# A change to a kernel

A Trainium2 kernel in Tile for eight cores. Each change is traced through the code before it is run; then its result is given, and at the end why.

## The inputs

From the reference program:

~~~python
kernel_name = 'mk_recurrent_d1_jaxref_r8_381217'
~~~

The reference program's inputs, by name, type and shape, before any split over the cores:

~~~text
L0_attn_x: bfloat16 [8, 256, 128]
L0_attn_wq: bfloat16 [1024, 128]
L0_attn_w_kv_down: bfloat16 [64, 128]
L0_attn_w_k_up: bfloat16 [1024, 64]
L0_attn_w_v_up: bfloat16 [1024, 64]
L0_attn_wo: bfloat16 [128, 1024]
L0_ffn_gate_w: bfloat16 [128, 8]
L0_ffn_gate_b: bfloat16 [8]
L0_ffn_w1: bfloat16 [8, 128, 512]
L0_ffn_b1: bfloat16 [8, 512]
L0_ffn_w2: bfloat16 [8, 512, 128]
L0_ffn_b2: bfloat16 [8, 128]
~~~

## The kernel

This version passes the check below.

~~~python
import numpy as np
import ml_dtypes
from concourse import mybir, bass
F = mybir.dt.float32
B = mybir.dt.bfloat16
U32 = mybir.dt.uint32
I32 = mybir.dt.int32
A = mybir.ActivationFunctionType
O = mybir.AluOpType
E = 7
POOL_E = (1, 3, 5)
ORDER = """
fill:t fill:t fill:t fill:t fill:t fill:t fill:t fill:t fill:t fill:t fill:t fill:t fill:t fill:t fill:t fill:t bn0:v
TxT:t misc:g bn1:v sgw:t fill:t fill:t ag0:v exT:s fill:t sg:v ag1:v fill:t fill:t vpe:v nmean:v lgt:t fill:t pow:g
fill:t lga1:v fill:t lga0:v Twk0:t Twd:t Twk1:t lgb0:v xn0:v ewd:s mx0:v Twq0:t xn1:v ewk00:s ix0:v lgb1:v ewk11:s
Txn1:t ewk10:v Txn0:t Twq1:t mx1:v exn1:s ewk01:v fill:t fill:t exn0:s fill:t ix1:v ewq11:s ewq00:v lat1:t lat0:t
esb:v lat2:t ewq01:s elat1:v fill:t es:v bes:t elat0:s kp11:t onef1:v ewq10:s ees:v kp10:t elat2:s kp01:t onef0:v
ke11:s nm5:v qp00:t oneh:v qp11:t xm5:g nm3:v ke10:s qp10:t xm2:v L171:t kc11:v qe11:s L170:t xm3:g L121:t nm1:v xm6:v
qe10:s L151:t L150:t ks10:g qc11:v qe00:s L130:t qs10:v two0:t ke01:s qc10:v L120:t L131:t qs00:v ks11:g two1:t qs11:v
qp01:t xm0:v kp00:t qe01:s ewo1:v L160:t xm1:g L101:t xm4:v ke00:s wvo1:t qs01:v ka11:g L141:t qc01:v ewvo1:s L111:t
ewo0:v L110:t L100:t ks01:v wvo0:t kc10:v kc00:g sc113:t kc01:v L140:t ka10:v sc112:t gelu0:s L161:t ewvo0:v ks00:g
sc110:t gelu1:s sc111:t ka01:v m2000:t table:s m2110:t qc00:v m2100:t ka00:v m2101:t m2102:t m2103:t m2001:t ex113:s
ym10:v m2002:t ex111:s m2003:t dm13:g m2111:t ex110:s m2112:t ym00:v sc002:t ex112:s sc003:t dm10:v sc001:t dm11:v
sc000:t dm12:g m2113:t m310:t ex003:s ym11:v m2010:t ex002:s m2011:t dm03:v m2012:t m311:t ex000:s dm02:v sc103:t
m2013:t th1:s ex001:s dm00:g sc102:t gg1:v av03:t ym01:v sc100:t dm01:g sc101:t rec03:v av00:t nrm03:v av02:t ex103:s
m300:t rec00:v rec02:v tra03:t nrm00:v ex102:s m301:t av01:t nrm02:v th0:s av13:t ex101:s rec01:v eat03:v av12:t
nrm01:v tra02:t ex100:s woo03:t gg0:v tra00:t tra01:t rec12:v eat02:v av11:t eat00:s rec13:v av10:t nrm12:v eat01:s
woo02:t nrm13:s rec11:v woo00:t rec10:v woo01:t nrm11:v tra12:t fina0:v tra11:t eat12:s nrm10:v tra13:t eat11:s
finb0:v woo12:t eat13:v tra10:t woo11:t eat10:v woo13:t woo10:t fina1:v finb1:v
"""
BANK = dict(kv.split("=") for kv in """
warm=7 xT=0 g=1 wk=0 wd=1 wq=2 xn=1 lat=3 lat2=1 es=0 k11=4 k10=5 k01=3 q00=2 q11=1 q10=0 h1=4 h0=6 wo=0 q01=3 k00=2
wvo1=7 wvo0=0 s110=7 s111=2 s112=3 s113=1 y00=6 y11=0 y10=4 s000=2 s001=4 s002=1 s003=5 y1=3 y01=6 s100=1 s101=0
s102=5 s103=7 av03=2 av00=4 av02=6 y0=3 at0=2 av01=7 av13=4 av12=5 o0=6 av11=7 av10=1 at1=5 o1=6
""".split())
def input_shard_spec():
    return {"L0_attn_x": (("core_a", "core_b", "hbm"), None, None)}
def _tables():
    order = np.array([2 * y + c for c in range(2) for y in range(16)])
    inv = 1.0 / 10000.0 ** (np.arange(0, 64, 2, dtype=np.float32) / 64.0)
    fr = (np.arange(256, dtype=np.float32)[:, None] * inv[None, :].astype(np.float32)).T[order]
    cos = np.tile(np.cos(fr), (4, 1))
    sin = np.tile(np.sin(fr), (4, 1))
    return np.concatenate([cos, sin, -sin], axis=1).astype(np.float32)
def kernel(tc, ins, outs):
    nc = tc.nc
    bf = ml_dtypes.bfloat16
    out = outs[0]
    x = ins["L0_attn_x"][0]
    wq, wkd, wku, wvu, wo = (ins["L0_attn_" + n] for n in ("wq", "w_kv_down", "w_k_up", "w_v_up", "wo"))
    gw, gb, w1, b1, w2, b2 = (ins["L0_ffn_" + n] for n in ("gate_w", "gate_b", "w1", "b1", "w2", "b2"))
    trig_d = nc.inline_tensor(_tables().astype(bf), name="trig")
    small = np.zeros((128, 16), np.float32)
    small[:, 0:8] = np.arange(8)[None, :]
    small[0:8, 8] = np.arange(8)
    small_d = nc.inline_tensor(small, name="small")
    with tc.sbuf_pool(name="sb", bufs=1) as sb, tc.psum_pool(name="pm", bufs=1) as pm, tc.manual_schedule():
        def T(shape, dt, name):
            return sb.tile(shape, dt, name=name)
        R = {}
        def op(name):
            def reg(fn):
                R[name] = fn
                return fn
            return reg
        psum = {}
        def P(name, dt=F):
            if name not in psum:
                psum[name] = pm.tile([128, 512 if dt == F else 1024], dt, name="p_" + name, tag="b" + BANK[name])
            return psum[name]
        def evac(e, dst, src):
            if e == "s":
                nc.scalar.activation(dst, src, A.Copy)
            else:
                nc.vector.tensor_copy(dst, src)
        ones = T([128, 256], B, "ones")
        nc.vector.memset(ones[:], 1.0)
        warm = T([128, 1], F, "warm")
        nc.scalar.activation(warm[:], ones[:, 0:1], A.Gelu)
        ident = T([128, 128], B, "ident")
        nc.gpsimd.affine_select(ident[:], ones[:, 0:128], pattern=[[1, 128]], base=0, channel_multiplier=-1,
                                compare_op=O.is_equal, fill=0.0)
        mhalf = T([128, 2], F, "mhalf")
        nc.gpsimd.memset(mhalf[:], -0.5)
        wvbd = T([128, 8, 128], B, "wvbd")
        nc.vector.memset(wvbd[:], 0.0)
        tri = T([128, 128], B, "tri")
        xt = T([128, 2, 128], B, "xt")
        nc.sync.dma_start(out=xt[:], in_=x.rearrange("(t p) d -> p t d", p=128))
        wku_n = T([128, 8, 64], B, "wku_n")
        nc.scalar.dma_start(out=wku_n[:].rearrange("p (i c) l -> p i c l", c=2), in_=wku.rearrange("(i p c) l -> p i c l", i=4, c=2))
        gw_s = T([128, 8], B, "gw_s")
        nc.sync.dma_start(out=gw_s[:], in_=gw[:, :])
        wq_n = T([128, 8, 128], B, "wq_n")
        nc.scalar.dma_start(out=wq_n[:].rearrange("p (i c) d -> p i c d", c=2), in_=wq.rearrange("(i p c) d -> p i c d", i=4, c=2))
        wkd_n = T([64, 128], B, "wkd_n")
        nc.sync.dma_start(out=wkd_n[:], in_=wkd[:, :])
        gb_s = T([128, 8], B, "gb_s")
        nc.gpsimd.dma_start(out=gb_s[:], in_=gb.rearrange("(o e) -> o e", o=1).broadcast_to([128, 8]))
        small_s = T([128, 16], F, "small_s")
        nc.gpsimd.dma_start(out=small_s[:], in_=small_d[:, :])
        trig = T([128, 3, 256], B, "trig")
        nc.sync.dma_start(out=trig[:], in_=trig_d[:, :].rearrange("p (a t) -> p a t", a=3))
        w1_s = [T([128, n, 512], B, f"w1_{o}") for o, n in ((0, 2), (2, 3), (5, 2))]
        for w, (o, n) in zip(w1_s, ((0, 2), (2, 3), (5, 2))):
            nc.sync.dma_start(out=w[:], in_=w1[1 + o:1 + o + n].rearrange("e d h -> d e h"))
        b1_s = T([8, 512], B, "b1_s")
        nc.gpsimd.dma_start(out=b1_s[:], in_=b1[:, :])
        wo_n = T([128, 8, 128], B, "wo_n")
        nc.sync.dma_start(out=wo_n[:], in_=wo.rearrange("o (c d) -> o c d", d=128))
        wv4 = wvu.rearrange("(c two d) l -> two d c l", two=2, d=64)
        nc.sync.dma_start(out=wvbd[0:64, :, 0:64], in_=wv4[0])
        nc.sync.dma_start(out=wvbd[64:128, :, 64:128], in_=wv4[1])
        b2_s = T([8, 128], B, "b2_s")
        nc.sync.dma_start(out=b2_s[:], in_=b2[:, :])
        w2_s = [T([128, n, 4, 128], B, f"w2_{o}") for o, n in ((0, 4), (4, 3))]
        for w, (o, n) in zip(w2_s, ((0, 4), (4, 3))):
            nc.sync.dma_start(out=w[:], in_=w2[1 + o:1 + o + n].rearrange("e (p c) d -> p e c d", c=4))
        iota8 = small_s[:, 0:8]
        iotap = small_s[0:8, 8:9]
        lat1 = T([128, 2, 65], B, "lat1")
        pw = P("warm")
        @op("fill")
        def _(e):
            nc.tensor.matmul(pw[:, 0:128], lhsT=ones[:, 0:128], rhs=ones[:, 0:128], start=True, stop=True)
        st = T([128, 2, 6], F, "st")
        mv = T([128, 2, 2], F, "mv")
        rstd = T([128, 2], F, "rstd")
        vpe = T([128, 2], F, "vpe")
        nmean = T([128, 2], F, "nmean")
        xT = T([128, 2, 128], B, "xT")
        xn = T([128, 2, 128], B, "xn")
        xnT = T([128, 2, 128], B, "xnT")
        xnT2 = xnT[:].rearrange("p a b -> p (a b)")
        sg = T([128, 8], F, "sg")
        lg0 = T([128, 2, 8], F, "lg0")
        lg = T([128, 2, 8], F, "lg")
        latT = T([64, 2, 128], B, "latT")
        for t in range(2):
            op(f"bn{t}")(lambda e, t=t: nc.vector.bn_stats(st[:, t, :], xt[:, t, :]))
            op(f"ag{t}")(lambda e, t=t: nc.vector.bn_aggr(mv[:, t, :], st[:, t, :]))
            op(f"xn{t}")(lambda e, t=t: nc.vector.tensor_scalar(xn[:, t, :], xt[:, t, :], mv[:, t, 0:1], rstd[:, t:t + 1], op0=O.subtract, op1=O.mult))
            op(f"Txn{t}")(lambda e, t=t: nc.tensor.transpose(P("xn", B)[:, t * 128:(t + 1) * 128], xn[:, t, :], ident[:]))
            op(f"exn{t}")(lambda e, t=t: evac(e, xnT[:, t, :], P("xn", B)[:, t * 128:(t + 1) * 128]))
            op(f"lat{t}")(lambda e, t=t: nc.tensor.matmul(P("lat")[0:64, t * 128:(t + 1) * 128], lhsT=wdT[:], rhs=xnT[:, t, :], start=True, stop=True))
            op(f"elat{t}")(lambda e, t=t: evac(e, latT[:, t, :], P("lat")[0:64, t * 128:(t + 1) * 128]))
            op(f"lga{t}")(lambda e, t=t: nc.vector.scalar_tensor_tensor(lg0[:, t, :], sg[:], nmean[:, t:t + 1], P("g")[:, t * 8:t * 8 + 8], op0=O.mult, op1=O.add))
            op(f"lgb{t}")(lambda e, t=t: nc.vector.scalar_tensor_tensor(lg[:, t, :], lg0[:, t, :], rstd[:, t:t + 1], gb_s[:], op0=O.mult, op1=O.add))
        op("vpe")(lambda e: nc.vector.tensor_scalar(vpe[:], mv[:, :, 1], 1e-5, None, op0=O.add))
        op("pow")(lambda e: nc.gpsimd.tensor_tensor(rstd[:], vpe[:], mhalf[:], op=O.pow))
        op("nmean")(lambda e: nc.vector.tensor_scalar(nmean[:], mv[:, :, 0], -1.0, None, op0=O.mult))
        @op("misc")
        def _(e):
            nc.gpsimd.memset(lat1[:], 1.0)
            nc.gpsimd.affine_select(tri[:], ones[:, 0:128], pattern=[[1, 128]], base=0, channel_multiplier=-1,
                                    compare_op=O.is_ge, fill=0.0)
        @op("TxT")
        def _(e):
            for t in range(2):
                nc.tensor.transpose(P("xT", B)[:, t * 128:(t + 1) * 128], xt[:, t, :], ident[:])
        op("exT")(lambda e: evac(e, xT[:].rearrange("p a b -> p (a b)"), P("xT", B)[:, 0:256]))
        op("sgw")(lambda e: nc.tensor.matmul(P("g")[:, 16:24], lhsT=ones[:, 0:128], rhs=gw_s[:], start=True, stop=True))
        @op("lgt")
        def _(e):
            for t in range(2):
                nc.tensor.matmul(P("g")[:, t * 8:t * 8 + 8], lhsT=xT[:, t, :], rhs=gw_s[:], start=True, stop=True)
        op("sg")(lambda e: nc.vector.tensor_copy(sg[:], P("g")[:, 16:24]))
        wkT = T([64, 4, 2, 4, 2, 16], B, "wkT")
        wqT = T([128, 4, 2, 4, 2, 16], B, "wqT")
        wdT = T([128, 64], B, "wdT")
        op("Twd")(lambda e: nc.tensor.transpose(P("wd", B)[:, 0:64], wkd_n[:], ident[0:64, 0:64]))
        op("ewd")(lambda e: evac(e, wdT[:], P("wd", B)[:, 0:64]))
        for n, w, dst, rows in (("wk", wku_n, wkT, 64), ("wq", wq_n, wqT, 128)):
            def Tw(e, n, w, rows, hh):
                for c in range(4 * hh, 4 * hh + 4):
                    nc.tensor.transpose(P(n, B)[0:rows, c * 128:(c + 1) * 128], w[:, c, :], ident[:])
            def ew(e, n, dst, rows, a, c):
                v = P(n, B)[0:rows, :].rearrange("d (i c g a y) -> d g a i c y", i=4, c=2, g=4, a=2)
                evac(e, dst[:, :, a, :, c], v[:, :, a, :, c])
            for hh in range(2):
                op(f"T{n}{hh}")(lambda e, n=n, w=w, rows=rows, hh=hh: Tw(e, n, w, rows, hh))
            for a in range(2):
                for c in range(2):
                    op(f"e{n}{a}{c}")(lambda e, n=n, dst=dst, rows=rows, a=a, c=c: ew(e, n, dst, rows, a, c))
        @op("lat2")
        def _(e):
            for t in range(2):
                nc.tensor.matmul(P("lat2")[:, t * 64:(t + 1) * 64], lhsT=xnT[:, t, :], rhs=wdT[:], start=True, stop=True)
        op("elat2")(lambda e: evac(e, lat1[:, :, 0:64], P("lat2")[:, 0:128].rearrange("p (t l) -> p t l", t=2)))
        mx = T([128, 2, 8], F, "mx")
        ix = T([128, 2, 8], U32, "ix")
        es = T([128, 2], F, "es")
        esb = T([128, 2], B, "esb")
        onef = T([128, 2, 8], F, "onef")
        esbc = T([128, 256], B, "esbc")
        xmT = T([128, E, 256], B, "xmT")
        nmask = T([128, E, 256], B, "nmask")
        onehT = T([8, 2, 128], B, "onehT")
        onehT2 = onehT[:].rearrange("p a b -> p (a b)")
        for t in range(2):
            op(f"mx{t}")(lambda e, t=t: nc.vector.max(mx[:, t, :], lg[:, t, :]))
            op(f"ix{t}")(lambda e, t=t: nc.vector.max_index(ix[:, t, :], mx[:, t, :], lg[:, t, :]))
            op(f"onef{t}")(lambda e, t=t: nc.vector.tensor_scalar(onef[:, t, :], iota8, es[:, t:t + 1], None, op0=O.is_equal))
        op("esb")(lambda e: nc.vector.tensor_tensor(esb[:], ix[:, :, 0], ix[:, :, 1], op=O.max))
        op("es")(lambda e: nc.vector.tensor_copy(es[:], esb[:]))
        @op("bes")
        def _(e):
            for t in range(2):
                nc.tensor.matmul(P("es")[:, t * 128:(t + 1) * 128], lhsT=esb[:, t:t + 1].to_broadcast([128, 128]), rhs=ident[:], start=True, stop=True)
        op("ees")(lambda e: evac(e, esbc[:], P("es")[:, 0:256]))
        op("oneh")(lambda e: nc.vector.tensor_scalar(onehT2, esbc[0:8, :], iotap, None, op0=O.is_equal))
        for x_ in range(E):
            if x_ in POOL_E:
                op(f"nm{x_}")(lambda e, x_=x_: nc.vector.tensor_scalar(nmask[:, x_], esbc[:], float(x_ + 1), None, op0=O.is_equal))
                op(f"xm{x_}")(lambda e, x_=x_: nc.gpsimd.tensor_tensor(xmT[:, x_, :], nmask[:, x_], xnT2, op=O.mult))
            else:
                op(f"xm{x_}")(lambda e, x_=x_: nc.vector.scalar_tensor_tensor(xmT[:, x_, :], esbc[:], float(x_ + 1), xnT2, op0=O.is_equal, op1=O.mult))
        qr, kr, qc, qs, kc, ks, kk = ([T([128, 4, 2, 128], B, f"{n}{t}") for t in range(2)]
                                      for n in ("qr", "kr", "qc", "qs", "kc", "ks", "kk"))
        eng = {"v": nc.vector, "g": nc.gpsimd}
        for n, w, src, r, c, s in (("q", wqT, xnT, qr, qc, qs), ("k", wkT, latT, kr, kc, ks)):
            for t in range(2):
                for gg in range(2):
                    def proj(e, n=n, w=w, src=src, t=t, gg=gg):
                        p = P(f"{n}{t}{gg}")
                        for g2 in range(2):
                            for a in range(2):
                                nc.tensor.matmul(p[:, (g2 * 2 + a) * 128:(g2 * 2 + a + 1) * 128],
                                                 lhsT=w[:, gg * 2 + g2, a].rearrange("d i c y -> d (i c y)"), rhs=src[:, t, :], start=True, stop=True)
                    def pev(e, n=n, r=r, t=t, gg=gg):
                        evac(e, r[t][:, 2 * gg:2 * gg + 2].rearrange("p g a t -> p (g a t)"), P(f"{n}{t}{gg}")[:])
                    def rc(e, r=r, c=c, t=t, gg=gg):
                        cosb = trig[:, 0, t * 128:(t + 1) * 128]
                        eng[e].tensor_tensor(c[t][:, 2 * gg:2 * gg + 2].rearrange("p g a t -> p (g a) t"),
                                             r[t][:, 2 * gg:2 * gg + 2].rearrange("p g a t -> p (g a) t"),
                                             cosb.unsqueeze(1).to_broadcast([128, 4, 128]), op=O.mult)
                    def rs(e, r=r, s=s, t=t, gg=gg):
                        sinb = trig[:, 1:3, t * 128:(t + 1) * 128]
                        eng[e].tensor_tensor(s[t][:, 2 * gg:2 * gg + 2], r[t][:, 2 * gg:2 * gg + 2],
                                             sinb.unsqueeze(1).to_broadcast([128, 2, 2, 128]), op=O.mult)
                    op(f"{n}p{t}{gg}")(proj)
                    op(f"{n}e{t}{gg}")(pev)
                    op(f"{n}c{t}{gg}")(rc)
                    op(f"{n}s{t}{gg}")(rs)
                    if n == "k":
                        def ka(e, t=t, gg=gg):
                            g = slice(2 * gg, 2 * gg + 2)
                            for a in range(2):
                                eng[e].tensor_tensor(kk[t][:, g, a], kc[t][:, g, a], ks[t][:, g, 1 - a], op=O.add)
                        op(f"ka{t}{gg}")(ka)
        w1v = [w[:].rearrange("d e (p c) -> d e c p", c=4) for w in w1_s]
        w1e = [w1v[0][:, 0], w1v[0][:, 1], w1v[1][:, 0], w1v[1][:, 1], w1v[1][:, 2], w1v[2][:, 0], w1v[2][:, 1]]
        b1v = b1_s[:].rearrange("e (p c) -> e c p", c=4)
        hT = T([128, 4, 256], B, "hT")
        done1 = [0, 0]
        for hh in range(2):
            def l1(e, x_, hh):
                for j, c in enumerate((2 * hh, 2 * hh + 1)):
                    nc.tensor.matmul(P(f"h{hh}")[:, j * 256:(j + 1) * 256], lhsT=(w1e[x_] if x_ < E else b1v)[:, c, :],
                                     rhs=xmT[:, x_] if x_ < E else onehT2,
                                     start=(done1[hh] == 0 and j == 0), stop=(done1[hh] == E and j == 1))
                done1[hh] += 1
            for x_ in range(E + 1):
                op(f"L1{x_}{hh}")(lambda e, x_=x_, hh=hh: l1(e, x_, hh))
            op(f"gelu{hh}")(lambda e, hh=hh: nc.scalar.activation(hT[:, 2 * hh:2 * hh + 2, :].rearrange("p c t -> p (c t)"), P(f"h{hh}")[:], A.Gelu))
        op("table")(lambda e: nc.scalar.activation(warm[:], ones[:, 0:1], A.Exp))
        PT = {}
        for qb, kb in ((0, 0), (1, 0), (1, 1)):
            for g in range(4):
                def sc(e, qb=qb, kb=kb, g=g):
                    n = 0
                    for a in range(2):
                        for rhs in (qc[qb][:, g, a], qs[qb][:, g, 1 - a]):
                            for i in range(4):
                                nc.tensor.matmul(P(f"s{qb}{kb}{i}")[:, g * 128:(g + 1) * 128], lhsT=kk[kb][32 * i:32 * i + 32, g, a, :],
                                                 rhs=rhs[32 * i:32 * i + 32], start=(n == 0), stop=(n == 3),
                                                 tile_position=(32 * i, 0))
                            n += 1
                op(f"sc{qb}{kb}{g}")(sc)
            for i in range(4):
                PT[qb, kb, i] = T([128, 4, 128], B, f"e{qb}{kb}{i}")
                op(f"ex{qb}{kb}{i}")(lambda e, qb=qb, kb=kb, i=i: nc.scalar.activation(
                    PT[qb, kb, i][:].rearrange("p g q -> p (g q)"), P(f"s{qb}{kb}{i}")[:], A.Exp, scale=0.125))
                def dm(e, t):
                    if e == "v":
                        nc.vector.tensor_tensor(t[:], t[:], tri[:].unsqueeze(1).to_broadcast([128, 4, 128]), op=O.mult)
                    else:
                        nc.gpsimd.affine_select(t[:], t[:], pattern=[[0, 4], [1, 128]], base=0, channel_multiplier=-1,
                                                compare_op=O.is_ge, fill=0.0)
                if qb == kb:
                    op(f"dm{qb}{i}")(lambda e, t=PT[qb, kb, i]: dm(e, t))
        An = [T([128, 16, 64], B, f"An{t}") for t in range(2)]
        AT = [T([128, 8, 128], B, f"AT{t}") for t in range(2)]
        rl = [T([128, 16], F, f"rl{t}") for t in range(2)]
        woT = T([128, 8, 128], B, "woT")
        wvo = T([128, 8, 128], B, "wvo")
        gg_ = [T([128, 128], F, f"g{t}") for t in range(2)]
        tmp = [T([128, 128], F, f"tmp{t}") for t in range(2)]
        mine = [T([128, 128], B, f"mine{t}") for t in range(2)]
        every = [T([128, 8, 128], B, f"every{t}") for t in range(2)]
        for hh in range(2):
            def two(e, hh):
                for c in range(4 * hh, 4 * hh + 4):
                    nc.tensor.transpose(P("wo", B)[:, c * 128:(c + 1) * 128], wo_n[:, c, :], ident[:])
            def twvo(e, hh):
                for c in range(4):
                    nc.tensor.matmul(P(f"wvo{hh}")[:, c * 128:(c + 1) * 128], lhsT=wvbd[:, 4 * hh + c, :], rhs=woT[:, 4 * hh + c, :], start=True, stop=True)
            op(f"two{hh}")(lambda e, hh=hh: two(e, hh))
            op(f"ewo{hh}")(lambda e, hh=hh: evac(e, woT[:, 4 * hh:4 * hh + 4].rearrange("p c o -> p (c o)"), P("wo", B)[:, 512 * hh:512 * hh + 512]))
            op(f"wvo{hh}")(lambda e, hh=hh: twvo(e, hh))
            op(f"ewvo{hh}")(lambda e, hh=hh: evac(e, wvo[:, 4 * hh:4 * hh + 4].rearrange("p c o -> p (c o)"), P(f"wvo{hh}")[:]))
        done_s = {}
        def av(qb, i, sfx=""):
            p = P(f"av{qb}{i}{sfx}")[:, 0:260].rearrange("p (g l) -> p g l", g=4)
            for g in range(4):
                for kb in range(qb + 1):
                    nc.tensor.matmul(p[:, g, :], lhsT=PT[qb, kb, i][:, g, :], rhs=lat1[:, kb, :], start=(kb == 0), stop=(kb == qb))
        def rec(qb, i, sfx=""):
            p = P(f"av{qb}{i}{sfx}")[:, 0:260].rearrange("p (g l) -> p g l", g=4)
            nc.vector.reciprocal(rl[qb][:, 4 * i:4 * i + 4], p[:, :, 64])
        def nrm(qb, i, e, sfx=""):
            p = P(f"av{qb}{i}{sfx}")[:, 0:260].rearrange("p (g l) -> p g l", g=4)
            if e == "v":
                nc.vector.tensor_tensor(An[qb][:, 4 * i:4 * i + 4, :], p[:, :, 0:64],
                                        rl[qb][:, 4 * i:4 * i + 4].unsqueeze(2).to_broadcast([128, 4, 64]), op=O.mult)
            else:
                for g in range(4):
                    nc.scalar.activation(An[qb][:, 4 * i + g, :], p[:, g, 0:64], A.Copy, scale=rl[qb][:, 4 * i + g:4 * i + g + 1])
        def tra(qb, i, sfx=""):
            for c in (2 * i, 2 * i + 1):
                nc.tensor.transpose(P(f"at{qb}{sfx}", B)[:, c * 128:(c + 1) * 128], An[qb][:, 2 * c:2 * c + 2, :].rearrange("p h l -> p (h l)"), ident[:])
        def eat(qb, i, e, sfx=""):
            evac(e, AT[qb][:, 2 * i:2 * i + 2].rearrange("p c t -> p (c t)"), P(f"at{qb}{sfx}", B)[:, 256 * i:256 * i + 256])
        def woo(qb, i, sfx=""):
            k = f"o{qb}{sfx}"
            n = done_s.get(k, 0)
            for j, c in enumerate((2 * i, 2 * i + 1)):
                nc.tensor.matmul(P(k)[:, 0:128], lhsT=AT[qb][:, c, :], rhs=wvo[:, c, :], start=(n == 0 and j == 0), stop=(n == 3 and j == 1))
            done_s[k] = n + 1
        def fina(t, sfx=""):
            nc.vector.tensor_tensor(tmp[t][:], P(f"o{t}{sfx}")[:, 0:128], gg_[t][:], op=O.mult)
        for qb in range(2):
            for i in range(4):
                op(f"av{qb}{i}")(lambda e, qb=qb, i=i: av(qb, i))
                op(f"rec{qb}{i}")(lambda e, qb=qb, i=i: rec(qb, i))
                op(f"nrm{qb}{i}")(lambda e, qb=qb, i=i: nrm(qb, i, e))
                op(f"tra{qb}{i}")(lambda e, qb=qb, i=i: tra(qb, i))
                op(f"eat{qb}{i}")(lambda e, qb=qb, i=i: eat(qb, i, e))
                op(f"woo{qb}{i}")(lambda e, qb=qb, i=i: woo(qb, i))
            op(f"fina{qb}")(lambda e, qb=qb: fina(qb))
            op(f"finb{qb}")(lambda e, qb=qb: eng[e].tensor_tensor(mine[qb][:], tmp[qb][:], xt[:, qb, :], op=O.add))
        ym = [T([128, E, 128], B, f"ym{t}") for t in range(2)]
        th = [T([128, 128], F, f"th{t}") for t in range(2)]
        for t in range(2):
            for hh, (o, n) in enumerate(((0, 4), (4, 3))):
                def m2(e, t=t, hh=hh, c=0, n=n):
                    nc.tensor.matmul(P(f"y{t}{hh}")[:, 0:n * 128].rearrange("p (e o) -> p e o", e=n), lhsT=hT[:, c, t * 128:(t + 1) * 128],
                                     rhs=w2_s[hh][:, :, c, :], start=(c == 0), stop=(c == 3))
                for c in range(4):
                    op(f"m2{t}{hh}{c}")(lambda e, f=m2, c=c: f(e, c=c))
                op(f"ym{t}{hh}")(lambda e, t=t, hh=hh, o=o, n=n: nc.vector.tensor_tensor(
                    ym[t][:, o:o + n, :], P(f"y{t}{hh}")[:, 0:n * 128].rearrange("p (e o) -> p e o", e=n),
                    onef[:, t, 1 + o:1 + o + n].unsqueeze(2).to_broadcast([128, n, 128]), op=O.mult))
            def m3(e, t, hh):
                if hh == 0:
                    nc.tensor.matmul(P(f"y{t}")[:, 0:128], lhsT=onehT[:, t, :], rhs=b2_s[:], start=True, stop=False)
                for x_ in (range(4), range(4, E))[hh]:
                    nc.tensor.matmul(P(f"y{t}")[:, 0:128], lhsT=ident[:], rhs=ym[t][:, x_, :], start=False, stop=(x_ == E - 1))
            for hh in range(2):
                op(f"m3{t}{hh}")(lambda e, t=t, hh=hh: m3(e, t, hh))
            op(f"th{t}")(lambda e, t=t: nc.scalar.activation(th[t][:], P(f"y{t}")[:, 0:128], A.Tanh))
            op(f"gg{t}")(lambda e, t=t: nc.vector.scalar_tensor_tensor(gg_[t][:], th[t][:], 1.0, P(f"y{t}")[:, 0:128], op0=O.add, op1=O.mult))
        def guard(t):
            pass
        def send(t):
            with tc.collective(replica_groups=[list(range(8))], shared_outs=[every[t][:]], sems=1) as cc:
                (recv,) = cc.sems
                guard(t)
                cc.remote_dma_broadcast_einops(every[t][:], mine[t][:], remote_sem=recv, repeat="R p f -> S p R f")
                cc.wait_inc(recv, 16, acquire=[every[t][:]])
            nc.sync.dma_start(out=out[:, t * 128:(t + 1) * 128, :].rearrange("b p d -> p b d"), in_=every[t][:])
        for o in ORDER.split():
            name, e = o.split(":")
            R[name](e)
        send(0)
        send(1)
~~~

## The check

Each version is built for the chip and then run in the instruction-level simulator with its race detector on. The run must end, and the outputs must be finite and agree with the reference within bounds. A version can fail by a data race, a semaphore race, a deadlock, NaN or inf, wrong values, a read of memory that it has not written, or a refusal by the build. The simulator fills memory that was never written with NaN and refuses most reads of bytes that still belong to an earlier tile. Tile gives a tile its slot at its first write; tiles of one tag take their slots in the order in which the code first writes them, while other ready work may be reordered; a deadlock over slots is found when the kernel is built. The race detector takes semaphore waits and drains, with what follows from them, as order. Queue order serves between TensorE's matmuls and transposes, except in the row-tile case below; on another engine it does not order a compute instruction's write after an earlier compute instruction's read, whatever the distance. It also counts as data races, when nothing orders them, two engines on one PSUM bank and 32-partition quadrant, reads included; two matmuls from different row tiles of one tiling mode into one bank and quadrant; and two Pool instructions in which different Q7 cores both read or both write the same 16 partitions, the cores being counted from each operand's start partition. A wait on an engine's compute instruction covers its earlier compute instructions. Most reads of SBUF or PSUM bytes last written under another tensor's name are refused, padding included.

## Change 1, to the kernel above

~~~diff
--- before.py
+++ after.py
@@ -8,30 +8,30 @@
 A = mybir.ActivationFunctionType
 O = mybir.AluOpType
 E = 7
-POOL_E = (1, 3, 5)
+QADD = (1, 1)
 ORDER = """
 fill:t fill:t fill:t fill:t fill:t fill:t fill:t fill:t fill:t fill:t fill:t fill:t fill:t fill:t fill:t fill:t bn0:v
-TxT:t misc:g bn1:v sgw:t fill:t fill:t ag0:v exT:s fill:t sg:v ag1:v fill:t fill:t vpe:v nmean:v lgt:t fill:t pow:g
-fill:t lga1:v fill:t lga0:v Twk0:t Twd:t Twk1:t lgb0:v xn0:v ewd:s mx0:v Twq0:t xn1:v ewk00:s ix0:v lgb1:v ewk11:s
-Txn1:t ewk10:v Txn0:t Twq1:t mx1:v exn1:s ewk01:v fill:t fill:t exn0:s fill:t ix1:v ewq11:s ewq00:v lat1:t lat0:t
-esb:v lat2:t ewq01:s elat1:v fill:t es:v bes:t elat0:s kp11:t onef1:v ewq10:s ees:v kp10:t elat2:s kp01:t onef0:v
-ke11:s nm5:v qp00:t oneh:v qp11:t xm5:g nm3:v ke10:s qp10:t xm2:v L171:t kc11:v qe11:s L170:t xm3:g L121:t nm1:v xm6:v
-qe10:s L151:t L150:t ks10:g qc11:v qe00:s L130:t qs10:v two0:t ke01:s qc10:v L120:t L131:t qs00:v ks11:g two1:t qs11:v
-qp01:t xm0:v kp00:t qe01:s ewo1:v L160:t xm1:g L101:t xm4:v ke00:s wvo1:t qs01:v ka11:g L141:t qc01:v ewvo1:s L111:t
-ewo0:v L110:t L100:t ks01:v wvo0:t kc10:v kc00:g sc113:t kc01:v L140:t ka10:v sc112:t gelu0:s L161:t ewvo0:v ks00:g
-sc110:t gelu1:s sc111:t ka01:v m2000:t table:s m2110:t qc00:v m2100:t ka00:v m2101:t m2102:t m2103:t m2001:t ex113:s
-ym10:v m2002:t ex111:s m2003:t dm13:g m2111:t ex110:s m2112:t ym00:v sc002:t ex112:s sc003:t dm10:v sc001:t dm11:v
-sc000:t dm12:g m2113:t m310:t ex003:s ym11:v m2010:t ex002:s m2011:t dm03:v m2012:t m311:t ex000:s dm02:v sc103:t
-m2013:t th1:s ex001:s dm00:g sc102:t gg1:v av03:t ym01:v sc100:t dm01:g sc101:t rec03:v av00:t nrm03:v av02:t ex103:s
-m300:t rec00:v rec02:v tra03:t nrm00:v ex102:s m301:t av01:t nrm02:v th0:s av13:t ex101:s rec01:v eat03:v av12:t
-nrm01:v tra02:t ex100:s woo03:t gg0:v tra00:t tra01:t rec12:v eat02:v av11:t eat00:s rec13:v av10:t nrm12:v eat01:s
-woo02:t nrm13:s rec11:v woo00:t rec10:v woo01:t nrm11:v tra12:t fina0:v tra11:t eat12:s nrm10:v tra13:t eat11:s
-finb0:v woo12:t eat13:v tra10:t woo11:t eat10:v woo13:t woo10:t fina1:v finb1:v
+TxT:t misc:g bn1:v sgw:t fill:t fill:t ag0:v exT:s fill:t sg:v ag1:v fill:t fill:t nmean:v vpe:v lgt:t fill:t pow:g
+fill:t lga1:v Twk0:t lga0:v Twk1:t ewk01:v Twd:t fill:t ewk00:v fill:t ewk11:s xn0:v fill:t ewd:s fill:t lgb0:v
+ewk10:s Twq0:t lgb1:v mx0:v xn1:v Txn0:t mx1:v Twq1:t ix0:v ix1:v exn0:v Txn1:t esb:v fill:t ewq00:v ewq11:s lat0:t
+es:v bes:t exn1:s ewq10:v ewq01:s onef0:v two1:t elat0:v ees:s lat1:t onef1:v lat2:t qp10:t elat1:s nm3:v elat2:s
+qp00:t nm1:v nm6:v qe10:s kp1:t nm4:v nm0:v xm6:g kp0:t nm2:v qe00:s xm0:v qp01:t oneh:v two0:t xm2:g ke11:s ke01:v
+L110:t qe01:s L100:t kc11:v L1b:t ke10:s ks01:v qs00:g L111:t qs10:v L120:t ke00:s ks11:v L161:t ewo0:s nm5:v L131:t
+kc10:g ka11:v L130:t ewo1:s xm4:v wvo0:t ks00:v L121:t ewvo0:s L151:t qs01:v kc00:g qc00:v L150:t L141:t qc01:v L101:t
+kc01:v qa00:g L140:t qa01:v gelu1:s L160:t qp11:t ka01:v gelu0:s wvo1:t ks10:v sc003:t qe11:s qc10:g ka00:v m2110:t
+table:s m2100:t ka10:v m2111:t qc11:v sc000:t qs11:g sc001:t ewvo1:v m2000:t m2112:t m2113:t qa10:v sc002:t m2010:t
+ym11:v qa11:g m2011:t ex001:s m2012:t m2013:t ex003:s m2101:t dm01:v m2102:t ex002:s ym01:v m2001:t dm03:g av01:t
+ex000:s dm02:v sc112:t sc110:t rec01:v sc111:t dm00:v av02:t nrm01:s sc113:t m2002:t rec02:v m2103:t nrm02:v ex111:s
+m2003:t ym10:v av00:t ex113:s av03:t tra02:t rec00:v dm11:v ex110:s m310:t dm13:g rec03:v nrm00:v ex112:s tra01:t
+m311:t dm10:v tra00:t eat01:s nrm03:v dm12:g sc101:t th1:s sc100:t eat00:s ym00:v sc102:t sc103:t tra03:t ex100:s
+woo01:t gg1:v woo00:t eat02:v ex103:s m300:t woo02:t eat03:s av13:t ex101:s av10:t ex102:s rec13:v m301:t rec10:v
+av11:t nrm13:s nrm10:v av12:t rec11:v tra10:t nrm11:v th0:s woo03:t tra13:t rec12:v eat10:s gg0:v tra11:t nrm12:v
+eat13:s woo10:t fina0:v eat11:s tra12:t finb0:v woo13:t eat12:v woo11:t woo12:t fina1:v finb1:v
 """
 BANK = dict(kv.split("=") for kv in """
-warm=7 xT=0 g=1 wk=0 wd=1 wq=2 xn=1 lat=3 lat2=1 es=0 k11=4 k10=5 k01=3 q00=2 q11=1 q10=0 h1=4 h0=6 wo=0 q01=3 k00=2
-wvo1=7 wvo0=0 s110=7 s111=2 s112=3 s113=1 y00=6 y11=0 y10=4 s000=2 s001=4 s002=1 s003=5 y1=3 y01=6 s100=1 s101=0
-s102=5 s103=7 av03=2 av00=4 av02=6 y0=3 at0=2 av01=7 av13=4 av12=5 o0=6 av11=7 av10=1 at1=5 o1=6
+warm=7 xT=0 g=1 wk=0 wd=1 wq=2 xn=0 lat=1 es=3 wo=4 lat2=0 q10=2 q00=3 k10=1 k11=5 k00=0 k01=6 q01=2 h0=3 h1=5 wvo0=7
+q11=7 wvo1=4 s000=5 s001=0 s002=1 s003=2 y11=3 y10=6 y00=7 y01=4 av01=2 s110=4 s111=1 s112=0 s113=3 av02=5 av00=2
+av03=5 at0=1 y1=6 s100=0 s101=2 s102=4 s103=3 o0=5 y0=6 av13=3 av10=1 av11=2 av12=4 at1=1 o1=2
 """.split())
 def input_shard_spec():
     return {"L0_attn_x": (("core_a", "core_b", "hbm"), None, None)}
@@ -52,7 +52,7 @@
     trig_d = nc.inline_tensor(_tables().astype(bf), name="trig")
     small = np.zeros((128, 16), np.float32)
     small[:, 0:8] = np.arange(8)[None, :]
-    small[0:8, 8] = np.arange(8)
+    small[0:8, 8] = small[32:40, 8] = np.arange(8)
     small_d = nc.inline_tensor(small, name="small")
     with tc.sbuf_pool(name="sb", bufs=1) as sb, tc.psum_pool(name="pm", bufs=1) as pm, tc.manual_schedule():
         def T(shape, dt, name):
@@ -87,8 +87,9 @@
         tri = T([128, 128], B, "tri")
         xt = T([128, 2, 128], B, "xt")
         nc.sync.dma_start(out=xt[:], in_=x.rearrange("(t p) d -> p t d", p=128))
-        wku_n = T([128, 8, 64], B, "wku_n")
-        nc.scalar.dma_start(out=wku_n[:].rearrange("p (i c) l -> p i c l", c=2), in_=wku.rearrange("(i p c) l -> p i c l", i=4, c=2))
+        wku_n = T([128, 2, 2, 2, 64], B, "wku_n")
+        for i in range(4):
+            nc.scalar.dma_start(out=wku_n[32 * i:32 * i + 32], in_=wku[256 * i:256 * i + 256, :].rearrange("(gg h a y c) l -> h y gg a c l", gg=2, h=2, a=2, c=2))
         gw_s = T([128, 8], B, "gw_s")
         nc.sync.dma_start(out=gw_s[:], in_=gw[:, :])
         wq_n = T([128, 8, 128], B, "wq_n")
@@ -101,13 +102,14 @@
         nc.gpsimd.dma_start(out=small_s[:], in_=small_d[:, :])
         trig = T([128, 3, 256], B, "trig")
         nc.sync.dma_start(out=trig[:], in_=trig_d[:, :].rearrange("p (a t) -> p a t", a=3))
+        wo_n = T([128, 8, 128], B, "wo_n")
+        nc.sync.dma_start(out=wo_n[:], in_=wo.rearrange("o (c d) -> o c d", d=128))
         w1_s = [T([128, n, 512], B, f"w1_{o}") for o, n in ((0, 2), (2, 3), (5, 2))]
         for w, (o, n) in zip(w1_s, ((0, 2), (2, 3), (5, 2))):
             nc.sync.dma_start(out=w[:], in_=w1[1 + o:1 + o + n].rearrange("e d h -> d e h"))
-        b1_s = T([8, 512], B, "b1_s")
-        nc.gpsimd.dma_start(out=b1_s[:], in_=b1[:, :])
-        wo_n = T([128, 8, 128], B, "wo_n")
-        nc.sync.dma_start(out=wo_n[:], in_=wo.rearrange("o (c d) -> o c d", d=128))
+        b1_s = T([40, 512], B, "b1_s")
+        for r in (0, 32):
+            nc.gpsimd.dma_start(out=b1_s[r:r + 8, :], in_=b1[:, :])
         wv4 = wvu.rearrange("(c two d) l -> two d c l", two=2, d=64)
         nc.sync.dma_start(out=wvbd[0:64, :, 0:64], in_=wv4[0])
         nc.sync.dma_start(out=wvbd[64:128, :, 64:128], in_=wv4[1])
@@ -117,7 +119,7 @@
         for w, (o, n) in zip(w2_s, ((0, 4), (4, 3))):
             nc.sync.dma_start(out=w[:], in_=w2[1 + o:1 + o + n].rearrange("e (p c) d -> p e c d", c=4))
         iota8 = small_s[:, 0:8]
-        iotap = small_s[0:8, 8:9]
+        iotap = small_s[0:40, 8:9]
         lat1 = T([128, 2, 65], B, "lat1")
         pw = P("warm")
         @op("fill")
@@ -135,15 +137,15 @@
         sg = T([128, 8], F, "sg")
         lg0 = T([128, 2, 8], F, "lg0")
         lg = T([128, 2, 8], F, "lg")
-        latT = T([64, 2, 128], B, "latT")
+        latT = T([128, 2, 128], B, "latT")
         for t in range(2):
             op(f"bn{t}")(lambda e, t=t: nc.vector.bn_stats(st[:, t, :], xt[:, t, :]))
             op(f"ag{t}")(lambda e, t=t: nc.vector.bn_aggr(mv[:, t, :], st[:, t, :]))
             op(f"xn{t}")(lambda e, t=t: nc.vector.tensor_scalar(xn[:, t, :], xt[:, t, :], mv[:, t, 0:1], rstd[:, t:t + 1], op0=O.subtract, op1=O.mult))
             op(f"Txn{t}")(lambda e, t=t: nc.tensor.transpose(P("xn", B)[:, t * 128:(t + 1) * 128], xn[:, t, :], ident[:]))
             op(f"exn{t}")(lambda e, t=t: evac(e, xnT[:, t, :], P("xn", B)[:, t * 128:(t + 1) * 128]))
-            op(f"lat{t}")(lambda e, t=t: nc.tensor.matmul(P("lat")[0:64, t * 128:(t + 1) * 128], lhsT=wdT[:], rhs=xnT[:, t, :], start=True, stop=True))
-            op(f"elat{t}")(lambda e, t=t: evac(e, latT[:, t, :], P("lat")[0:64, t * 128:(t + 1) * 128]))
+            op(f"lat{t}")(lambda e, t=t: nc.tensor.matmul(P("lat")[:, t * 128:(t + 1) * 128], lhsT=wdT[:], rhs=xnT[:, t, :], start=True, stop=True))
+            op(f"elat{t}")(lambda e, t=t: evac(e, latT[:, t, :], P("lat")[:, t * 128:(t + 1) * 128]))
             op(f"lga{t}")(lambda e, t=t: nc.vector.scalar_tensor_tensor(lg0[:, t, :], sg[:], nmean[:, t:t + 1], P("g")[:, t * 8:t * 8 + 8], op0=O.mult, op1=O.add))
             op(f"lgb{t}")(lambda e, t=t: nc.vector.scalar_tensor_tensor(lg[:, t, :], lg0[:, t, :], rstd[:, t:t + 1], gb_s[:], op0=O.mult, op1=O.add))
         op("vpe")(lambda e: nc.vector.tensor_scalar(vpe[:], mv[:, :, 1], 1e-5, None, op0=O.add))
@@ -165,12 +167,21 @@
             for t in range(2):
                 nc.tensor.matmul(P("g")[:, t * 8:t * 8 + 8], lhsT=xT[:, t, :], rhs=gw_s[:], start=True, stop=True)
         op("sg")(lambda e: nc.vector.tensor_copy(sg[:], P("g")[:, 16:24]))
-        wkT = T([64, 4, 2, 4, 2, 16], B, "wkT")
+        wkT = T([128, 2, 2, 4, 2, 16], B, "wkT")
         wqT = T([128, 4, 2, 4, 2, 16], B, "wqT")
-        wdT = T([128, 64], B, "wdT")
+        wdT = T([128, 128], B, "wdT")
+        wkg = wku_n[:].rearrange("p gg a c l -> p a c gg l")
         op("Twd")(lambda e: nc.tensor.transpose(P("wd", B)[:, 0:64], wkd_n[:], ident[0:64, 0:64]))
-        op("ewd")(lambda e: evac(e, wdT[:], P("wd", B)[:, 0:64]))
-        for n, w, dst, rows in (("wk", wku_n, wkT, 64), ("wq", wq_n, wqT, 128)):
+        op("ewd")(lambda e: evac(e, wdT[:].rearrange("p (n l) -> p n l", n=2), P("wd", B)[:, 0:64].unsqueeze(1).to_broadcast([128, 2, 64])))
+        for a in range(2):
+            def Twk(e, a):
+                for c in range(2):
+                    nc.tensor.transpose(P("wk", B)[:, (2 * a + c) * 128:(2 * a + c + 1) * 128], wkg[:, a, c], ident[:])
+            op(f"Twk{a}")(lambda e, a=a: Twk(e, a))
+            for c in range(2):
+                op(f"ewk{a}{c}")(lambda e, a=a, c=c: evac(
+                    e, wkT[:, :, a, :, c], P("wk", B)[:, (2 * a + c) * 128:(2 * a + c + 1) * 128].rearrange("d (i h y) -> d h i y", i=4, h=2)))
+        for n, w, dst, rows in (("wq", wq_n, wqT, 128),):
             def Tw(e, n, w, rows, hh):
                 for c in range(4 * hh, 4 * hh + 4):
                     nc.tensor.transpose(P(n, B)[0:rows, c * 128:(c + 1) * 128], w[:, c, :], ident[:])
@@ -185,7 +196,7 @@
         @op("lat2")
         def _(e):
             for t in range(2):
-                nc.tensor.matmul(P("lat2")[:, t * 64:(t + 1) * 64], lhsT=xnT[:, t, :], rhs=wdT[:], start=True, stop=True)
+                nc.tensor.matmul(P("lat2")[:, t * 64:(t + 1) * 64], lhsT=xnT[:, t, :], rhs=wdT[:, 0:64], start=True, stop=True)
         op("elat2")(lambda e: evac(e, lat1[:, :, 0:64], P("lat2")[:, 0:128].rearrange("p (t l) -> p t l", t=2)))
         mx = T([128, 2, 8], F, "mx")
         ix = T([128, 2, 8], U32, "ix")
@@ -195,7 +206,7 @@
         esbc = T([128, 256], B, "esbc")
         xmT = T([128, E, 256], B, "xmT")
         nmask = T([128, E, 256], B, "nmask")
-        onehT = T([8, 2, 128], B, "onehT")
+        onehT = T([40, 2, 128], B, "onehT")
         onehT2 = onehT[:].rearrange("p a b -> p (a b)")
         for t in range(2):
             op(f"mx{t}")(lambda e, t=t: nc.vector.max(mx[:, t, :], lg[:, t, :]))
@@ -208,19 +219,25 @@
             for t in range(2):
                 nc.tensor.matmul(P("es")[:, t * 128:(t + 1) * 128], lhsT=esb[:, t:t + 1].to_broadcast([128, 128]), rhs=ident[:], start=True, stop=True)
         op("ees")(lambda e: evac(e, esbc[:], P("es")[:, 0:256]))
-        op("oneh")(lambda e: nc.vector.tensor_scalar(onehT2, esbc[0:8, :], iotap, None, op0=O.is_equal))
+        op("oneh")(lambda e: nc.vector.tensor_scalar(onehT2, esbc[0:40, :], iotap, None, op0=O.is_equal))
+        eng = {"v": nc.vector, "g": nc.gpsimd}
         for x_ in range(E):
-            if x_ in POOL_E:
-                op(f"nm{x_}")(lambda e, x_=x_: nc.vector.tensor_scalar(nmask[:, x_], esbc[:], float(x_ + 1), None, op0=O.is_equal))
-                op(f"xm{x_}")(lambda e, x_=x_: nc.gpsimd.tensor_tensor(xmT[:, x_, :], nmask[:, x_], xnT2, op=O.mult))
-            else:
-                op(f"xm{x_}")(lambda e, x_=x_: nc.vector.scalar_tensor_tensor(xmT[:, x_, :], esbc[:], float(x_ + 1), xnT2, op0=O.is_equal, op1=O.mult))
-        qr, kr, qc, qs, kc, ks, kk = ([T([128, 4, 2, 128], B, f"{n}{t}") for t in range(2)]
-                                      for n in ("qr", "kr", "qc", "qs", "kc", "ks", "kk"))
-        eng = {"v": nc.vector, "g": nc.gpsimd}
+            op(f"nm{x_}")(lambda e, x_=x_: nc.vector.tensor_scalar(nmask[:, x_], esbc[:], float(x_ + 1), None, op0=O.is_equal))
+        for o_, n_ in ((0, 2), (2, 2), (4, 2), (6, 1)):
+            op(f"xm{o_}")(lambda e, o_=o_, n_=n_: eng[e].tensor_tensor(
+                xmT[:, o_:o_ + n_, :], nmask[:, o_:o_ + n_, :], xnT2.unsqueeze(1).to_broadcast([128, n_, 256]), op=O.mult))
+        qr, kr, qc, qs, kc, ks, kk, qq = ([T([128, 4, 2, 128], B, f"{n}{t}") for t in range(2)]
+                                      for n in ("qr", "kr", "qc", "qs", "kc", "ks", "kk", "qq"))
         for n, w, src, r, c, s in (("q", wqT, xnT, qr, qc, qs), ("k", wkT, latT, kr, kc, ks)):
             for t in range(2):
                 for gg in range(2):
+                    def kproj(e, t=t):
+                        for g2 in range(2):
+                            for a in range(2):
+                                for h in range(2):
+                                    nc.tensor.matmul(P(f"k{t}{h}")[:, (g2 * 2 + a) * 128:(g2 * 2 + a + 1) * 128],
+                                                     lhsT=wkT[64 * h:64 * h + 64, g2, a].rearrange("d i c y -> d (i c y)"),
+                                                     rhs=latT[64 * h:64 * h + 64, t, :], start=True, stop=True, tile_position=(64 * h, 0))
                     def proj(e, n=n, w=w, src=src, t=t, gg=gg):
                         p = P(f"{n}{t}{gg}")
                         for g2 in range(2):
@@ -238,29 +255,40 @@
                         sinb = trig[:, 1:3, t * 128:(t + 1) * 128]
                         eng[e].tensor_tensor(s[t][:, 2 * gg:2 * gg + 2], r[t][:, 2 * gg:2 * gg + 2],
                                              sinb.unsqueeze(1).to_broadcast([128, 2, 2, 128]), op=O.mult)
-                    op(f"{n}p{t}{gg}")(proj)
+                    if n == "q":
+                        op(f"qp{t}{gg}")(proj)
+                    elif gg == 0:
+                        op(f"kp{t}")(kproj)
                     op(f"{n}e{t}{gg}")(pev)
                     op(f"{n}c{t}{gg}")(rc)
                     op(f"{n}s{t}{gg}")(rs)
-                    if n == "k":
-                        def ka(e, t=t, gg=gg):
-                            g = slice(2 * gg, 2 * gg + 2)
-                            for a in range(2):
-                                eng[e].tensor_tensor(kk[t][:, g, a], kc[t][:, g, a], ks[t][:, g, 1 - a], op=O.add)
-                        op(f"ka{t}{gg}")(ka)
+                    def ad(e, s=s, c=c, o=kk if n == "k" else qq, t=t, gg=gg):
+                        g = slice(2 * gg, 2 * gg + 2)
+                        for a in range(2):
+                            eng[e].tensor_tensor(o[t][:, g, a], c[t][:, g, a], s[t][:, g, 1 - a], op=O.add)
+                    op(f"{n}a{t}{gg}")(ad)
         w1v = [w[:].rearrange("d e (p c) -> d e c p", c=4) for w in w1_s]
         w1e = [w1v[0][:, 0], w1v[0][:, 1], w1v[1][:, 0], w1v[1][:, 1], w1v[1][:, 2], w1v[2][:, 0], w1v[2][:, 1]]
         b1v = b1_s[:].rearrange("e (p c) -> e c p", c=4)
         hT = T([128, 4, 256], B, "hT")
         done1 = [0, 0]
         for hh in range(2):
+            def l1b(e):
+                for j in range(2):
+                    for h in range(2):
+                        r = slice(32 * h, 32 * h + 8)
+                        nc.tensor.matmul(P(f"h{h}")[:, j * 256:(j + 1) * 256], lhsT=b1v[r, 2 * h + j, :], rhs=onehT2[r],
+                                         start=(done1[h] == 0 and j == 0), stop=(done1[h] == E and j == 1), tile_position=(32 * h, 0))
+                for h in range(2):
+                    done1[h] += 1
+            op("L1b")(l1b)
             def l1(e, x_, hh):
                 for j, c in enumerate((2 * hh, 2 * hh + 1)):
-                    nc.tensor.matmul(P(f"h{hh}")[:, j * 256:(j + 1) * 256], lhsT=(w1e[x_] if x_ < E else b1v)[:, c, :],
-                                     rhs=xmT[:, x_] if x_ < E else onehT2,
+                    nc.tensor.matmul(P(f"h{hh}")[:, j * 256:(j + 1) * 256], lhsT=w1e[x_][:, c, :],
+                                     rhs=xmT[:, x_],
                                      start=(done1[hh] == 0 and j == 0), stop=(done1[hh] == E and j == 1))
                 done1[hh] += 1
-            for x_ in range(E + 1):
+            for x_ in range(E):
                 op(f"L1{x_}{hh}")(lambda e, x_=x_, hh=hh: l1(e, x_, hh))
             op(f"gelu{hh}")(lambda e, hh=hh: nc.scalar.activation(hT[:, 2 * hh:2 * hh + 2, :].rearrange("p c t -> p (c t)"), P(f"h{hh}")[:], A.Gelu))
         op("table")(lambda e: nc.scalar.activation(warm[:], ones[:, 0:1], A.Exp))
@@ -269,11 +297,12 @@
             for g in range(4):
                 def sc(e, qb=qb, kb=kb, g=g):
                     n = 0
+                    last = 1 if QADD[qb] else 3
                     for a in range(2):
-                        for rhs in (qc[qb][:, g, a], qs[qb][:, g, 1 - a]):
+                        for rhs in (qq[qb][:, g, a],) if QADD[qb] else (qc[qb][:, g, a], qs[qb][:, g, 1 - a]):
                             for i in range(4):
                                 nc.tensor.matmul(P(f"s{qb}{kb}{i}")[:, g * 128:(g + 1) * 128], lhsT=kk[kb][32 * i:32 * i + 32, g, a, :],
-                                                 rhs=rhs[32 * i:32 * i + 32], start=(n == 0), stop=(n == 3),
+                                                 rhs=rhs[32 * i:32 * i + 32], start=(n == 0), stop=(n == last),
                                                  tile_position=(32 * i, 0))
                             n += 1
                 op(f"sc{qb}{kb}{g}")(sc)
@@ -363,7 +392,7 @@
                     onef[:, t, 1 + o:1 + o + n].unsqueeze(2).to_broadcast([128, n, 128]), op=O.mult))
             def m3(e, t, hh):
                 if hh == 0:
-                    nc.tensor.matmul(P(f"y{t}")[:, 0:128], lhsT=onehT[:, t, :], rhs=b2_s[:], start=True, stop=False)
+                    nc.tensor.matmul(P(f"y{t}")[:, 0:128], lhsT=onehT[0:8, t, :], rhs=b2_s[:], start=True, stop=False)
                 for x_ in (range(4), range(4, E))[hh]:
                     nc.tensor.matmul(P(f"y{t}")[:, 0:128], lhsT=ident[:], rhs=ym[t][:, x_, :], start=False, stop=(x_ == E - 1))
             for hh in range(2):
~~~

### Trace

1. Hunks in order.
 - `POOL_E` goes and `QADD = (1, 1)` comes. `ORDER` is rewritten: `kp1`, `kp0`, `L1b`, `qa..`, all seven `nm`, and `xm0/2/4/6`. `BANK` is reassigned.
 - `small[32:40, 8]` is also filled. `wku_n` becomes [128,2,2,2,64] with four DMAs. The `wo_n` load moves up. `b1_s` becomes [40,512] with two loads. `iotap` covers 40 partitions.
 - `latT`, `wdT` and `wkT` use 128 partitions. The `Twk`/`ewk` pair is new. `lat2` reads `wdT[:, 0:64]`.
 - `onehT` becomes [40,2,128]. The `xm` ops are paired and broadcast. `qq` and `kproj` are new, and `ad` serves q and k.
 - `l1b` uses row tiles for the bias. `sc` uses `qq`. `m3` reads `onehT[0:8]`.

2. The `wku_n` load. Old row index: i·256 + p·2 + c, with p = g·32 + a·16 + y. New split `(gg h a y c)`: gg·128 + h·64 + a·32 + y·2 + c, which is the same row with g = 2gg + h. For i=0 the destination is partitions 0..31, for i=3 96..127, ordered (h y), free (gg a c l). Every byte of `wku_n` is written: 32·512 elements per DMA on both sides. The source carries dims h, y, gg, a and a mergeable (c l); the destination has one partition dim for h and y. Does the builder accept 6 dims against 5 and five source levels after merging? The Trainium skill does not say, and the printed lines show no limit. This stays an open risk of refusal.

3. `Twk`. `wkg[:, a, c]` is [128, gg, l], 128 columns at gg step 256. The transpose to columns (2a+c)·128 gives partitions (gg l) and columns (i h y), with a last column of 511, inside the bank. `ewk` rearranges to [128, h, i, y] and writes `wkT[:, :, a, :, c]`, also [128,2,4,16]. All four (a, c) pairs appear: ewk01, ewk00, ewk11, ewk10. The 3-D transpose operand is element steps along the partition, which is expressible; whether the builder wants two dims is not shown.

4. Duplicated latent. `ewd` reads 64 PSUM columns with a zero step twice and writes all 128 of `wdT`. `lat` then yields rows 0..63 and 64..127 alike, and `elat` copies all 128. `lat2` takes 64 columns, as before.

5. `kproj`. For h=0 the operands are partitions 0..63, tile (0,0), output `k{t}0`; for h=1, 64..127, tile (64,0), output `k{t}1`. First trip g2=0, a=0 writes columns 0..127, the last writes 384..511. Here h plays gg, and `pev` reads `k{t}{gg}` into g = 2gg+g2, which agrees. Do two row tiles share a bank? k10=1, k11=5, k00=0, k01=6: no. The PSUM page of the Trainium skill makes such sharing a collision, and these four banks avoid it.

6. `l1b`. `oneh` writes partitions 0..39 of `onehT` from `esbc[0:40]` and `iotap`; rows 32..39 hold 0..7 through `small`. `b1_s` rows 0..7 and 32..39 are loaded, and only those are read; rows 8..31 are never touched. h=0 goes to h0 (bank 3), h=1 to h1 (bank 5).
 Start flags: order for hh=0 is L110, L100, L1b, L120, L130, L150, L140, L160, eight in all. L110 starts, and L160 sees done1=7 and stops. For hh=1: L1b, L111, L161, L131, L121, L151, L141, L101. L1b sees done1[1]=0, so j=0 starts and clears the whole bank's bits on all four quadrants; j=1 overwrites at clear bits. L101 stops.
 Can tile (32,0) and the full-array L111 in bank 5 collide? The stated rule names row tiles of one tiling mode, and the full array is a different mode. Only one 32-row tile, at row 32, ever writes h1. This closes.

7. Rotary and scores. `ad` forms qq[a] = qc[a] + qs[1-a]. The old scores summed kk·qc[a] and kk·qs[1-a], so the sum is the same apart from one bf16 rounding. n runs 0, 1 with `last = 1`, so start and stop fall on the first and last. Four row tiles go to banks 5,0,1,2 for s00x, 4,1,0,3 for s11x, and 0,2,4,3 for s10x: distinct in each call.

8. Are operands written before use in `ORDER`? sc003 needs qa01 and ka01, both earlier. sc000 needs qa00 and ka00: earlier. sc112 needs qa11 and ka11, sc110 needs qa10 and ka10: earlier. qa00 follows qc00 and qs00; qa11 follows qc11 and qs11. xm6 follows nm6, xm0 follows nm0 and nm1, xm2 follows nm2 and nm3, xm4 follows nm4 and nm5. kp1 follows elat0, elat1 and all `ewk`. qp10 follows exn1 and all four `ewq`. wvo0 and wvo1 follow ewo0 and ewo1. Every `av` follows its `ex` and `dm`.

9. Slots, as each bank has one. Would a last reader sit behind the next first write?
 - Bank 0: xT, wk, xn, lat2, k00, s001, s112, s100. exT before Twk0; ewk10 before Txn0; exn1 before lat2; elat2 before kp0; ke00 before sc003; ex001 before sc112; ex112 before sc101.
 - Bank 1: g, wd, lat, k10, s002, s111, at0, av10, at1. lga0 before Twd, ewd before lat0, elat1 before kp1, ke10 before sc003, ex002 before sc112, ex111 before tra02, eat03 before av10, nrm10 before tra10.
 - Bank 2: wq, q10, q01, s003, av01, av00, s101, av11, o1. ewq01, qe10, qe01, ex003, nrm01, nrm00, ex101, nrm11 each precede the successor.
 - Bank 3: es, q00, h0, y11, s113, s103, av13, by ees, qe00, gelu0, ym11, ex113, ex103.
 - Bank 4: wo, wvo1, y01, s110, s102, av12, by ewo1, ewvo1, ym01, ex110, ex102.
 - Bank 5: k11, h1, s000, av02, av03, o0, by ke11, gelu1, ex000, nrm02, nrm03.
 - Bank 6: k01, y10, y1, y0, by ke01, ym10, gg1.
 - Bank 7: warm, wvo0, q11, y00; the last fill precedes wvo0, then ewvo0, qe11.
 No cycle arises, and every name used has a bank.

10. Engines. Pool ops take SBUF only (`misc`, `pow`, `xm6`, `xm2`, `kc`, `qc`, `qs`, `qa`, `dm`), all starting at partition 0, so core shares line up. The Vector page's quadrant rule is met: two-input ops start at quadrant 0. `m3` with `onehT[0:8]` keeps K=8 against `b2_s`.

11. Weighing. Values, start flags, bank lifetimes and row-tile banks all close. The riskiest new access is L1b's row tile at 32 starting h1, closed by `h0=3 h1=5` and the start flag at done1[1]=0. What remains is acceptance by the builder of the many-dim `wku` DMA and the 3-D transpose operand, on which no printed line decides. The forecast is a pass, with refusal by the build as the main alternative.

Verdict before the run: it passes the check (chance of passing: 77 in 100).

### Result

The version was refused by the build.

~~~text
AssertionError: matmul: the stationary operand (lhsT) lowers to [[512, 128], [256, 2], [1, 64]], which must be a [K, M] pattern with exactly one free dimension (got 3 dims including the partition dim); slice or rearrange lhsT so its free dims merge (the compiler back end: "RHS AP can only have one free dimension")
~~~

## Trying a fix

Step 3 left this operand open. In `wku_n`, `gg` steps 2·2·64 = 256 and `l` steps 1, so `wkg[:, a, c]` is the message's [[512, 128], [256, 2], [1, 64]]: unmergeable. A repack with `gg` beside `l` supplies one 128-element run, leaving the load's patterns alone.

~~~diff
--- before.py
+++ after.py
@@ -172,10 +172,12 @@
         wdT = T([128, 128], B, "wdT")
         wkg = wku_n[:].rearrange("p gg a c l -> p a c gg l")
+        wkr = T([128, 2, 2, 2, 64], B, "wkr")
         op("Twd")(lambda e: nc.tensor.transpose(P("wd", B)[:, 0:64], wkd_n[:], ident[0:64, 0:64]))
         op("ewd")(lambda e: evac(e, wdT[:].rearrange("p (n l) -> p n l", n=2), P("wd", B)[:, 0:64].unsqueeze(1).to_broadcast([128, 2, 64])))
         for a in range(2):
             def Twk(e, a):
+                nc.vector.tensor_copy(wkr[:, a], wkg[:, a])
                 for c in range(2):
-                    nc.tensor.transpose(P("wk", B)[:, (2 * a + c) * 128:(2 * a + c + 1) * 128], wkg[:, a, c], ident[:])
+                    nc.tensor.transpose(P("wk", B)[:, (2 * a + c) * 128:(2 * a + c + 1) * 128], wkr[:, a, c].rearrange("p gg l -> p (gg l)"), ident[:])
             op(f"Twk{a}")(lambda e, a=a: Twk(e, a))
             for c in range(2):
~~~

Each transpose now reads 128 adjacent columns in the order (gg l), so the values and the `ewk` reads stay as they were. The two Vector copies have three free dims, touch no PSUM bank and wait only for the `wku_n` loads, so they add no slot cycle; `wkr` takes 1 KiB per partition. The remaining risk is a fault that the refusal hid, most likely in the row-tiled `kproj` or `l1b`, or in the later lowering of the many-dim load. Chance of passing: 80 in 100.

The patched version was refused by the build.

~~~text
ValueError: Unable to balance aps with more than 3 dims for APs wku_n_115 and L0_attn_w_k_up with shapes [32, 4, 1, 1, 128] and [2, 16, 2, 2, 128]; aps [[512, 32], [128, 4], [1, 1], [1, 1], [1, 128]] and [[4096, 2], [128, 16], [8192, 2], [2048, 2], [1, 128]]
Generated at kernel.py:92
ant_traceback:   File "test.py", line 543, in test_kernel
_ret = kernel(tc, ins, outs)
File "kernel.py", line 92, in kernel
nc.scalar.dma_start(out=wku_n[32 * i:32 * i + 32], in_=wku[256 * i:256 * i + 256, :].rearrange("(gg h a y c) l -> h y gg a c l", gg=2, h=2, a=2, c=2))
I-116: ACT DMACopy out=[sym_ap(wku_n_115)] in=[sym_ap(L0_attn_w_k_up)] queue=qActDynamicHW mode=Copy oob_is_err=True cce_op=AluOpType.bypass single_packet=False ant_dge_precooked=False  update:S[DMAHW4_88]+=16 layer=timed_kernel
~~~

### A second try, on top of the first

The first fault is gone: the build passes the transposes and now refuses the `wku_n` load they hid, the risk in step 2. In elements the source is `h` 4096, `y` 128, `gg` 8192, `a` 2048 and a run of 128: five dims, none mergeable in that order, as the change put `h y` on the partitions. The balancer allows three. Within each `i`, though, the row is (2·gg + h)·64 + (16·a + y)·2 + c, so `a y` merges to 32 at 128 and `gg h` to 4 at 4096. A repair has to supply such a source. Putting `a y` on the partitions gives it in the same four loads; keeping `h y` would need sixteen. `Twk` then selects `h`, and `ewk` reads columns (i a y). The other printed loads keep at most three dims.

~~~diff
--- before.py
+++ after.py
@@ -90,5 +90,5 @@
         wku_n = T([128, 2, 2, 2, 64], B, "wku_n")
         for i in range(4):
-            nc.scalar.dma_start(out=wku_n[32 * i:32 * i + 32], in_=wku[256 * i:256 * i + 256, :].rearrange("(gg h a y c) l -> h y gg a c l", gg=2, h=2, a=2, c=2))
+            nc.scalar.dma_start(out=wku_n[32 * i:32 * i + 32].rearrange("p gg h c l -> p (gg h) c l"), in_=wku[256 * i:256 * i + 256, :].rearrange("(g p c) l -> p g c l", g=4, c=2))
         gw_s = T([128, 8], B, "gw_s")
         nc.sync.dma_start(out=gw_s[:], in_=gw[:, :])
@@ -183,5 +183,5 @@
             for c in range(2):
                 op(f"ewk{a}{c}")(lambda e, a=a, c=c: evac(
-                    e, wkT[:, :, a, :, c], P("wk", B)[:, (2 * a + c) * 128:(2 * a + c + 1) * 128].rearrange("d (i h y) -> d h i y", i=4, h=2)))
+                    e, wkT[:, a, :, :, c], P("wk", B)[:, (2 * a + c) * 128:(2 * a + c + 1) * 128].rearrange("d (i a y) -> d a i y", i=4, a=2)))
         for n, w, dst, rows in (("wq", wq_n, wqT, 128),):
             def Tw(e, n, w, rows, hh):
~~~

The source becomes [128, 32], [4096, 4], [1, 128], the three-dim form of the load in the passing kernel. The index named `a` in `Twk` and `ewk` now selects `h`; the four pairs still fill all of `wkT`, whose order (h, a, i, c, y) is what `kproj` reads. Byte counts, banks and order stay. A wrong permutation would show as wrong values, but the row arithmetic closes. The main risk is a fault beyond this refusal, in the row-tiled matmuls or a race. Chance of passing: 83 in 100.

The patched version passed the check.

The run confirms that the repacked operand and the regrouped load build and give right values; the patched version was not run on a chip. The patch cures both refusals and keeps the four loads and the row tiles. It gives up feeding the transposes straight from `wku_n`: `wkr` and two Vector copies are added. The index called `a` in `Twk` and `ewk` now means h. Neither try's lines were proven one by one.

## Why change 1 failed

Two rules of the build decide the case, and its messages supply both. Outside the DoubleRow modes, a stationary operand must come to exactly one free dimension once its free dims merge, and for a TensorE transpose the data is that operand. A DMA whose two patterns cannot be balanced within three dims is refused as well.

Before the change both rules were met. `w[:, c, :]` was one contiguous run. The load `wku.rearrange("(i p c) l -> p i c l", i=4, c=2)` kept g, a and y together on the partitions, and its c and l merged, which left three dims.

The new load put h and y on the partitions and a in the free part. The row order is gg, h, a, y, c, so a stands between h and y and h stands between gg and a: neither pair could merge. The patch puts a and y on the partitions and leaves gg and h free, so each pair is adjacent in the row order. The copy into `wkr` then brings gg beside l.

On a chip. The build refuses this version, so no program exists and nothing reaches a chip.

The trace in hindsight. Step 3 reached the place and left it open: "whether the builder wants two dims is not shown". It called the operand "expressible" and moved on; step 11 kept the doubt only as a remainder and forecast a pass. The forecast rested on the assumption that an encodable pattern is also a legal stationary operand.

The printed code gave a strong hint. Multi-dimensional lhsT views are flattened explicitly there, as in `lhsT=w[:, gg * 2 + g2, a].rearrange("d i c y -> d (i c y)")` and, for a transpose, `.rearrange("p h l -> p (h l)")`. For `wkg[:, a, c]` no such grouping exists.

Step 2's worry, the DMA with many dims, was right too. The first refusal hid it, although the `dma_start` calls come before any op from `ORDER`: the message on the load came only once the transposes were accepted. Step 2 had counted five source levels, but held no limit against them. Every load of the passing kernel needs at most three dims, which should have weighed against a fourth and a fifth. With both places mended the patched version passed, so the simulator found no fault in the rest of the change.

To carry over. When a change re-lays a tile and slices it as the data of a TensorE transpose or, outside the DoubleRow modes, as lhsT, compute the steps and counts of the slice: the free dims must merge into one. As such an operand, a view whose free dims stay unmerged because of a gap between runs, such as count 64 under a step of 256, is refused by this build. Do the same for the load that fills the tile: after merging, both sides of the DMA must balance within three dims. A first refusal says nothing of a second doubt.
